# A change to a kernel

A Trainium2 kernel in raw Bass. Each change is traced through the code before it is run; then its result is given, and at the end why.

## The inputs

From the reference program:

~~~python
kernel_name = 'mk_seq_postln_d1_jaxref_r8_d150b4'
~~~

The reference program's inputs, by name, type and shape:

~~~text
L0_attn_x: float32 [16, 512, 128]
L0_attn_gamma: float32 [128]
L0_attn_w_q: float32 [128, 128]
L0_attn_w_kv: float32 [128, 256]
L0_attn_w_out: float32 [128, 128]
L0_ffn_w1_w: float32 [512, 128]
L0_ffn_w1_s: float32 [512]
L0_ffn_w2_w: float32 [512, 128]
L0_ffn_w2_s: float32 [512]
L0_ffn_h1_w: float32 [512, 512]
L0_ffn_h1_s: float32 [512]
L0_ffn_h2_w: float32 [512, 512]
L0_ffn_h2_s: float32 [512]
L0_ffn_w3_w: float32 [128, 512]
L0_ffn_w3_s: float32 [128]
~~~

## The kernel

This version passes the check below. Parts that the changes do not touch are left out, as marked.

~~~python
from contextlib import ExitStack
import concourse.bass as bass
from concourse import mybir
F32 = mybir.dt.float32
F32R = mybir.dt.float32r
ALU = mybir.AluOpType
ACT = mybir.ActivationFunctionType
AX = mybir.AxisListType
P = 128
H, DH = 8, 16
MAIN, REST = 128, 32
FEAT = MAIN + REST
DUP, ONE, PROD8 = 16, 23, 24
LN_EPS, DEN_EPS, NORM_EPS = 1e-5, 1e-5, 1e-12
FRONT, MIDDLE, FFN, TAIL = range(4)
RING = [(what, stage, n % 2) for n, (what, stage) in enumerate((
    ("state", MIDDLE), ("phi8", MIDDLE), ("phi9", MIDDLE), ("stateT", MIDDLE), ("xT", FRONT),
    ("phi0", MIDDLE), ("phi2", MIDDLE), ("qkv0", FRONT), ("phi4", MIDDLE), ("phi6", MIDDLE), ("qkv1", FRONT),
    ("phi1", MIDDLE), ("phi3", MIDDLE), ("qkv2", FRONT), ("phi5", MIDDLE), ("phi7", MIDDLE),
    ("out", MIDDLE), ("qkv3", FRONT)))]
FPS = [(what, stage, n % 4) for n, (what, stage) in enumerate((
    ("a0", FFN), ("b0", FFN), ("a1", FFN), ("b1", FFN), ("a2", FFN), ("b2", FFN), ("a3", FFN), ("b3", FFN),
    ("yT", TAIL), ("two0", FFN), ("two1", FFN), ("two2", FFN), ("two3", FFN),
    ("three0", FFN), ("three1", FFN), ("three2", FFN), ("three3", FFN), ("x1T", MIDDLE), ("y", FFN)))]
def is_positive(count):
    return not isinstance(count, int) or count > 0
def bank_of(table, what):
    return next(b for w, _, b in table if w == what)
def writes_before(table, batches, t, what, bank=None):
    if not isinstance(t, int):
        full = max(stage for _, stage, _ in table)
        per_step = sum(bank in (None, b) for _, _, b in table)
        return per_step * (t - full) + writes_before(table, batches, full, what, bank)
    at = [w for w, _, _ in table].index(what)
    return sum(bank in (None, b) and (step < t or n < at) and 0 <= step - stage < batches
               for step in range(t + 1) for n, (_, stage, b) in enumerate(table))
def build(nc, x, gamma, w_q, w_kv, w_out, w1t, s1, w2t, s2, h1t, hs1, h2t, hs2, w3t, s3, consts, out):
    B, N, D = x.shape
    HID = w1t.shape[1]
    NT = N // P
    KT = HID // P
# ... lines 42 to 44 left out
    with ExitStack() as ctx:
        def sb(name, shape, dt=F32):
            return ctx.enter_context(nc.sbuf_tensor(name, shape, dt))
        def sem(name):
            return ctx.enter_context(nc.semaphore(name))
        ring = ctx.enter_context(nc.psum_tensor("ring", [P, 2, 512], F32))
        acc = ctx.enter_context(nc.psum_tensor("acc", [P, 2, 512], F32))
        fps = ctx.enter_context(nc.psum_tensor("fps", [P, 4, 512], F32))
        w_qkv_raw = sb("w_qkv_raw", [P, 3, P])
        w_qkv = sb("w_qkv", [P, 3, P])
        w_o = sb("w_o", [P, P])
        const = sb("const", [P, P + 4 * DH + NT + 1])
        ident = const[:, 0:P]
        mask = const[:, P:P + 4 * DH].rearrange("p (h e) -> p h e", h=4)
        neg_half = const[:, P + 4 * DH:P + 4 * DH + NT]
        half_c = const[:, P + 4 * DH + NT:]
        col = sb("col", [P, 24])
        gam_c, s3_c = col[:, 0:1], col[:, 1:2]
        s1_c, s2_c, hs1_c, hs2_c = (col[:, 4 * n:4 * n + 4] for n in range(1, 5))
        WN = 2 * HID + 2 * KT * HID + KT * D
        w_hi = sb("w_hi", [P, WN], F32R)
        w_lo = sb("w_lo", [P, WN], F32R)
        o1, o2, oh1, oh2, o3 = 0, HID, 2 * HID, 2 * HID + KT * HID, 2 * HID + 2 * KT * HID
        x_b = [sb(f"x_b{p}", [P, NT, D]) for p in range(2)]
        sq = sb("sq", [P, NT, D])
        ss = sb("ss", [P, NT])
# ... lines 71 to 74 left out
        v_one = sb("v_one", [P, NT, H, 2 * DH])
        phi_k = sb("phi_k", [P, NT, H, FEAT])
# ... lines 77 to 81 left out
        w_main = sb("w_main", [P, 2, 4, 4, DH])
        w_rest = sb("w_rest", [P, 2, 2, 4, DH])
        phiT = sb("phiT", [P, 10, N])
        raw_a = phi_k[:, :, :, :].rearrange("p j h f -> p (j h f)")
        raw_b = phiT[:, :, :].rearrange("p f n -> p (f n)")
        den = sb("den", [P, N])
        rden = sb("rden", [P, N])
        att = sb("att", [P, N])
        x1p = sb("x1p", [P, NT, D])
        stats = sb("stats", [P, NT, 6])
        mv = sb("mv", [P, NT, 2])
        veps = sb("veps", [P, NT])
        rstd = sb("rstd", [P, NT])
        x1 = [sb(f"x1_{p}", [P, NT, D]) for p in range(2)]
        x1T = [sb(f"x1T_{n}", [P, N], F32R) for n in ("hi", "lo")]
        gate = sb("gate", [P, 2, N])
        h32 = sb("h32", [P, 4, N])
        hid = [[sb(f"hid{s}_{n}", [P, KT, N], F32R) for n in ("hi", "lo")] for s in range(2)]
        yT = sb("yT", [P, N])
        z = sb("z", [P, NT, D])
        zstats = sb("zstats", [P, NT, 6])
        zmv = sb("zmv", [P, NT, 2])
        zveps = sb("zveps", [P, NT])
        zrstd = sb("zrstd", [P, NT])
        o_b = sb("o_b", [P, NT, D])
        lo_max = sb("lo_max", [P, 1])
        lo_max1 = sb("lo_max1", [1, 1])
        consts_loaded, qkv_w_loaded, ffn_w_loaded = sem("consts_loaded"), sem("qkv_w_loaded"), sem("ffn_w_loaded")
        x_loaded = [sem(f"x_loaded{p}") for p in range(2)]
        stored = sem("stored")
        consts_set = sem("consts_set")
        lo_max_ready, lo_max_T, lo_max1_ready = sem("lo_max_ready"), sem("lo_max_T"), sem("lo_max1_ready")
        qkv_w_ready, w_hi_ready, w_ready = sem("qkv_w_ready"), sem("w_hi_ready"), sem("w_ready")
        sq_ready, ss_ready, ssc_ready, rn_ready, xn_ready = (
            sem(n) for n in ("sq_ready", "ss_ready", "ssc_ready", "rn_ready", "xn_ready"))
        ring_full = sem("ring_full")
# ... lines 118 to 120 left out
        acc_full = sem("acc_full")
        den_ready, rden_ready, att_ready = sem("den_ready"), sem("rden_ready"), sem("att_ready")
# ... lines 123 to 128 left out
        zmv_ready, zveps_ready, zrstd_ready, out_ready = (
            sem(n) for n in ( "zmv_ready", "zveps_ready", "zrstd_ready", "out_ready"))
        block = ctx.enter_context(nc.Block())
        def steps(eng, step):
            def peeled(t):
                step(t, t % 2, *(0 <= t - stage < B for stage in range(4)))
            for t in range(3):
                peeled(t)
            with eng.Fori(0, B // 2 - 2) as r:
                for half in range(2):
                    step(2 * r + 3 + half, (1 + half) % 2, True, True, True, True)
            for t in range(B - 1, B + 3):
                peeled(t)
        def written(table, t, what):
            return writes_before(table, B, t, what) + 1
        def read(table, t, what):
            return writes_before(table, B, t, what, bank_of(table, what)) + 1
        def is_last(t):
            return isinstance(t, int) and t == B - 1
        @block.sync
        def _(sp):
            sp.dma_start(x_b[0][:, :, :], x_d[0]).then_inc(x_loaded[0], 16)
            sp.dma_start(const[:, :], consts).then_inc(consts_loaded, 16)
            sp.dma_start(gam_c, gamma).then_inc(consts_loaded, 16)
            sp.dma_start(s3_c, s3).then_inc(consts_loaded, 16)
            for c, s in ((s1_c, s1), (s2_c, s2), (hs1_c, hs1), (hs2_c, hs2)):
                sp.dma_start(c, s).then_inc(consts_loaded, 16)
            sp.dma_start(w_qkv_raw[:, 0, :], w_kv[:, 0:P]).then_inc(qkv_w_loaded, 16)
            sp.dma_start(w_qkv_raw[:, 1, :], w_q).then_inc(qkv_w_loaded, 16)
            sp.dma_start(w_qkv_raw[:, 2, :], w_kv[:, P:2 * P]).then_inc(qkv_w_loaded, 16)
            sp.dma_start(w_o[:, :], w_out).then_inc(qkv_w_loaded, 16)
            for o, w, k in ((o1, w1t, 1), (o2, w2t, 1), (oh1, h1t, KT), (oh2, h2t, KT), (o3, w3t, KT)):
                n = w.shape[1]
                raw = raw_b[:, 0:k * n] if o == o3 else raw_a[:, o:o + k * n]
                sp.dma_start(raw.rearrange("p (k n) -> p k n", k=k),
                             w.rearrange("(k p) n -> p k n", p=P)).then_inc(ffn_w_loaded, 16)
            def step(t, par, front, middle, ffn, tail):
                if front and not is_last(t):
                    if middle:
                        sp.wait_ge(ring_free[bank_of(RING, "out")], read(RING, t, "out"))
                    sp.dma_start(x_b[1 - par][:, :, :],
                                 x_d[bass.ds(t + 1, 1)].rearrange("b p j d -> (b p) j d")
                                 ).then_inc(x_loaded[1 - par], 16)
                if tail:
                    sp.wait_ge(out_ready, t - 2)
                    sp.dma_start(out_d[bass.ds(t - 3, 1)].rearrange("b p j d -> (b p) j d"), o_b[:, :, :])\
                        .then_inc(stored, 16)
            steps(sp, step)
            sp.wait_ge(stored, 16 * B)
        @block.tensor
        def _(pe):
            def bank_wait(table, free, t, what):
                before = read(table, t, what) - 1
                if is_positive(before):
                    pe.wait_ge(free[bank_of(table, what)], before)
            def transpose_x(t):
                pe.wait_ge(xn_ready, t + 1)
                bank_wait(RING, ring_free, t, "xT")
                for j in range(NT):
                    mm = nc.tensor.transpose(ring[:, bank_of(RING, "xT"), j * P:(j + 1) * P], xn[:, j, :], ident)
                mm.then_inc(ring_full, 1)
            def project_qkv(t, j):
                if j == 0:
                    pe.wait_ge(ring_free[bank_of(RING, "xT")], read(RING, t, "xT"))
                bank_wait(RING, ring_free, t, f"qkv{j}")
                nc.tensor.matmul(ring[:, bank_of(RING, f"qkv{j}"), 0:3 * P], xnT[:, j * P:(j + 1) * P],
                                 w_qkv[:, :, :].rearrange("p a n -> p (a n)"),
                                 start=True, stop=True).then_inc(ring_full, 1)
            def state(t):
                bank = bank_of(RING, "state")
                bank_wait(RING, ring_free, t, "state")
                for g in range(2):
                    for j in range(NT):
                        if g == 0:
                            pe.wait_ge(phi_k_ready, NT * (t - 1) + j + 1)
                            pe.wait_ge(prod8_ready, NT * (t - 1) + j + 1)
                        for hh in range(4):
                            mm = nc.tensor.matmul(ring[32 * hh:32 * hh + 32, bank, g * FEAT:(g + 1) * FEAT],
# ... lines 207 to 209 left out
            def transpose_state(t):
                pe.wait_ge(ring_free[bank_of(RING, "state")], read(RING, t, "state"))
                bank_wait(RING, ring_free, t, "stateT")
                for g in range(2):
                    mm = nc.tensor.transpose(ring[:, bank_of(RING, "stateT"), g * P:(g + 1) * P],
                                             st[:, g, 0:MAIN], ident)
                mm.then_inc(ring_full, 1)
# ... lines 217 to 245 left out
            def project_out(t):
                pe.wait_ge(att_ready, t)
                bank_wait(RING, ring_free, t, "out")
                for j in range(NT):
                    mm = nc.tensor.matmul(ring[:, bank_of(RING, "out"), j * P:(j + 1) * P],
                                          att[:, j * P:(j + 1) * P], w_o[:, :], start=True, stop=True)
                mm.then_inc(ring_full, 1)
            def transpose_x1(t, par):
                pe.wait_ge(x1_ready, t)
                bank_wait(FPS, f_free, t, "x1T")
                for j in range(NT):
                    mm = nc.tensor.transpose(fps[:, bank_of(FPS, "x1T"), j * P:(j + 1) * P], x1[par][:, j, :], ident)
                mm.then_inc(f_full, 1)
            def product(bank, o, hi, lo, start, stop, with_lo):
                nc.tensor.matmul(fps[:, bank, :], w_hi[:, o:o + P], hi, start=start, stop=False)
                mm = nc.tensor.matmul(fps[:, bank, :], w_hi[:, o:o + P], lo, start=False, stop=stop and not with_lo)
                if with_lo:
                    mm = nc.tensor.matmul(fps[:, bank, :], w_lo[:, o:o + P], hi, start=False, stop=stop)
                return mm
            def layer1(t, m, with_lo):
                for what, o in ((f"a{m}", o1), (f"b{m}", o2)):
                    bank_wait(FPS, f_free, t, what)
                    if what == "a0":
                        pe.wait_ge(f_free[bank_of(FPS, "x1T")], read(FPS, t - 1, "x1T"))
                    product(bank_of(FPS, what), o + m * P, x1T[0][:, :], x1T[1][:, :], True, True, with_lo)\
                        .then_inc(f_full, 1)
            def hidden(t, what, o, wide, src, before, m, with_lo):
                bank_wait(FPS, f_free, t, what)
                for k in range(KT):
                    if m == 0:
                        pe.wait_ge(split_ready, 3 * KT * (t - 2) + before + k + 1)
                    mm = product(bank_of(FPS, what), o + k * wide + m * P, hid[src][0][:, k, :],
                                 hid[src][1][:, k, :], k == 0, k == KT - 1, with_lo)
                mm.then_inc(f_full, 1)
            def layer2(t, m, with_lo):
                hidden(t, f"two{m}", oh1, HID, 0, 0, m, with_lo)
            def layer3(t, m, with_lo):
                hidden(t, f"three{m}", oh2, HID, 1, KT, m, with_lo)
            def layer4(t, with_lo):
                hidden(t, "y", o3, D, 0, 2 * KT, 0, with_lo)
            def transpose_y(t):
                pe.wait_ge(f_free[bank_of(FPS, "y")], read(FPS, t - 1, "y"))
                bank_wait(FPS, f_free, t, "yT")
                for j in range(NT):
                    mm = nc.tensor.transpose(fps[:, bank_of(FPS, "yT"), j * P:(j + 1) * P], yT[:, j * P:(j + 1) * P],
                                             ident)
                mm.then_inc(f_full, 1)
            def program(with_lo):
                def step(t, par, front, middle, ffn, tail):
                    if ffn:
                        layer1(t, 0, with_lo)
# ... lines 297 to 352 left out
                        transpose_x1(t, 1 - par)
                    if ffn:
                        layer4(t, with_lo)
                steps(pe, step)
            pe.wait_ge(consts_loaded, 16 * 7)
            pe.wait_ge(qkv_w_ready, 3)
            pe.wait_ge(qkv_w_loaded, 16 * 4)
            pe.wait_ge(lo_max_ready, 1)
            nc.tensor.transpose(ring[0:1, 0, 0:P], lo_max[:, :], ident).then_inc(lo_max_T, 1)
            pe.wait_ge(lo_max1_ready, 1)
            lo_bits = pe.value_load(lo_max1[:, :].bitcast(mybir.dt.int32))
            with pe.If(lo_bits != 0):
                program(True)
            with pe.Else():
                program(False)
        @block.scalar
        def _(act):
            def square(t, par):
                act.wait_ge(x_loaded[par], 8 * (t + 2 - par))
                if is_positive(t):
                    act.wait_ge(ss_ready, t)
                nc.scalar.activation(sq[:, :, :], x_b[par][:, :, :], ACT.Square).then_inc(sq_ready, 1)
            def ring_copy(t, what, out, in_, scale=1.0, last=True):
                act.wait_ge(ring_full, written(RING, t, what))
                op = nc.scalar.activation(out, in_, ACT.Copy, scale=scale)
                if last:
                    op.then_inc(ring_free[bank_of(RING, what)], 1)
            def copy_qkv(t, j):
                bank = ring[:, bank_of(RING, f"qkv{j}"), :]
                k, q, v = (bank[:, a * P:(a + 1) * P].rearrange("p (h e) -> p h e", e=DH) for a in range(3))
                if is_positive(t) and j == 0:
                    act.wait_ge(phi_q_ready, NT * t)
                    act.wait_ge(prod8_ready, NT * t)
                for src, rest in ((k, phi_k[:, j, :, MAIN:FEAT]), (q, phi_qr[:, j, :, :])):
                    ring_copy(t, f"qkv{j}", rest[:, :, 0:DH], src, last=False)
                    ring_copy(t, f"qkv{j}", rest[:, :, DUP:ONE], src[:, :, 0:ONE - DUP], last=False)
                ring_copy(t, f"qkv{j}", v_one[:, j, :, 0:DH], v)
            def copy_state_T(t):
                src = ring[:, bank_of(RING, "stateT"), 0:2 * P].rearrange("p (c b n e) -> p c b n e", c=4, b=2, n=2)
                for nd in range(2):
                    ring_copy(t, "stateT", w_main[:, nd, :, 0:4:3, :], src[:, :, :, nd, :], half_c, last=(nd == 1))
            def copy_phi_T(t, *tiles):
                for f in tiles:
                    ring_copy(t, f"phi{f}", phiT[:, f, :], ring[:, bank_of(RING, f"phi{f}"), :])
            def x1_hi(t):
                act.wait_ge(f_full, written(FPS, t, "x1T"))
                nc.scalar.activation(x1T[0][:, :], fps[:, bank_of(FPS, "x1T"), :], ACT.Copy).then_inc(x1hi_ready, 1)
            def silu(t, m):
                act.wait_ge(f_full, written(FPS, t, f"a{m}"))
                if m >= 2:
                    act.wait_ge(f_free[bank_of(FPS, f"b{m - 2}")], read(FPS, t, f"b{m - 2}"))
                nc.scalar.activation(gate[:, m % 2, :], fps[:, bank_of(FPS, f"a{m}"), :], ACT.Silu,
                                     scale=s1_c[:, m:m + 1]).then_inc(f_free[bank_of(FPS, f"a{m}")], 1)
            def gelu(t, layer, m):
                what = f"{('two', 'three')[layer]}{m}"
                n = KT * (layer + 1) + m
                act.wait_ge(f_full, written(FPS, t, what))
                act.wait_ge(split_ready, 3 * KT * (t - 2) + n - 3)
                scale = (hs1_c, hs2_c)[layer][:, m:m + 1]
                bank = bank_of(FPS, what)
                nc.scalar.activation(h32[:, n % 4, :], fps[:, bank, :], ACT.Gelu, scale=scale)
                nc.scalar.activation(hid[1 - layer][0][:, m, :], fps[:, bank, :], ACT.Gelu, scale=scale)\
                    .then_inc(f_free[bank], 1)
            def copy_y(t):
                act.wait_ge(f_full, written(FPS, t, "y"))
                nc.scalar.activation(yT[:, :], fps[:, bank_of(FPS, "y"), :], ACT.Copy, scale=s3_c)\
                    .then_inc(f_free[bank_of(FPS, "y")], 1)
            def step(t, par, front, middle, ffn, tail):
                if ffn:
                    silu(t, 0)
                if front:
                    square(t, par)
                if middle:
                    ring_copy(t, "state", st[:, :, :].rearrange("p g f -> p (g f)"),
                              ring[:, bank_of(RING, "state"), 0:2 * FEAT])
                if ffn:
                    silu(t, 1)
                if middle:
                    copy_phi_T(t, 8, 9)
                if ffn:
                    silu(t, 2)
                if middle:
                    copy_state_T(t)
                if front:
                    ring_copy(t, "xT", xnT[:, :], ring[:, bank_of(RING, "xT"), :])
                if ffn:
                    silu(t, 3)
                if middle:
                    copy_phi_T(t, 0, 2)
                if front:
                    copy_qkv(t, 0)
                if middle:
                    copy_phi_T(t, 4, 6)
                if front:
                    copy_qkv(t, 1)
                if ffn:
                    gelu(t, 0, 0)
                if middle:
                    copy_phi_T(t, 1, 3)
                if front:
                    copy_qkv(t, 2)
                if middle:
                    copy_phi_T(t, 5, 7)
                if ffn:
                    gelu(t, 0, 1)
                    gelu(t, 0, 2)
                    gelu(t, 0, 3)
                    gelu(t, 1, 0)
                    gelu(t, 1, 1)
                    gelu(t, 1, 2)
                    gelu(t, 1, 3)
                if front:
                    copy_qkv(t, 3)
                if middle:
                    x1_hi(t)
                if ffn:
                    copy_y(t)
            act.wait_ge(consts_loaded, 16 * 7)
            act.wait_ge(consts_set, 1)
            steps(act, step)
        @block.vector
        def _(dve):
            def sum_squares(t):
                dve.wait_ge(sq_ready, t + 1)
                nc.vector.tensor_reduce(ss[:, :], sq[:, :, :], AX.X, ALU.add).then_inc(ss_ready, 1)
                dve.wait_ge(ss_ready, t + 1)
                if is_positive(t):
                    dve.wait_ge(rn_ready, t)
                nc.vector.tensor_scalar(ssc[:, :], ss[:, :], NORM_EPS ** 2, 1.0 / D, ALU.max, ALU.mult)\
                    .then_inc(ssc_ready, 1)
            def products(rest, out):
                base = rest[:, :, 0:DH]
                part, (hs, hn), (es, en) = base.ap[0], base.ap[1], base.ap[2]
                fixed = bass.AP(base.tensor, base.offset, [part, [hs, hn], [0, 8], [es, en]])
                moved = bass.AP(base.tensor, base.offset, [part, [hs, hn], [1, 8], [es, en]])
                return nc.vector.tensor_tensor(out.rearrange("p h (s e) -> p h s e", e=DH), fixed, moved, ALU.mult)
            def phi_k_main(t, j):
                dve.wait_ge(ring_free[bank_of(RING, f"qkv{j}")], read(RING, t, f"qkv{j}"))
                products(phi_k[:, j, :, MAIN:FEAT], phi_k[:, j, :, 0:MAIN]).then_inc(phi_k_ready, 1)
            def phi_q_main(t, j, middle):
                dve.wait_ge(ring_free[bank_of(RING, f"qkv{j}")], read(RING, t, f"qkv{j}"))
                if middle and j == 0:
                    dve.wait_ge(ring_full, written(RING, t, "phi7"))
                products(phi_qr[:, j, :, :], phi_qm[:, j, :, :]).then_inc(phi_q_ready, 1)
            def rest_T(t):
                dve.wait_ge(ring_free[bank_of(RING, "state")], read(RING, t, "state"))
                if is_positive(t - 1):
                    dve.wait_ge(w_rest_ready, 2 * t - 2)
                for g in range(2):
                    op = nc.vector.transpose(restT[:, g, :, :].rearrange("p n e -> p (n e)"), st[:, g, MAIN:FEAT])
                op.then_inc(restT_ready, 1)
            def normalise(t):
                dve.wait_ge(acc_full, 2 * t - 1)
                nc.vector.tensor_scalar(den[:, :], acc[:, 1, :], DEN_EPS, None, ALU.max).then_inc(den_ready, 1)
                dve.wait_ge(den_ready, t)
                nc.vector.reciprocal(rden[:, :], den[:, :]).then_inc(rden_ready, 1)
                dve.wait_ge(rden_ready, t)
                dve.wait_ge(acc_full, 2 * t)
                nc.vector.tensor_tensor(att[:, :], acc[:, 0, :], rden[:, :], ALU.mult).then_inc(att_ready, 1)
            def norm_scale(n, sm, mv2, rs, s_mv, s_rs, dst, ready):
                dve.wait_ge(s_mv, n + 1)
                dve.wait_ge(s_rs, n + 1)
                for j in range(NT):
                    op = nc.vector.tensor_scalar(dst[:, j, :], sm[:, j, :], mv2[:, j, 0:1], rs[:, j:j + 1],
                                                 ALU.subtract, ALU.mult)
                op.then_inc(ready, 1)
# ... lines 519 to 533 left out
            def sum_z(t, par):
                bank = bank_of(FPS, "yT")
                dve.wait_ge(f_full, written(FPS, t, "yT"))
                nc.vector.tensor_tensor(z[:, :, :].rearrange("p j d -> p (j d)"),
                                        x1[par][:, :, :].rearrange("p j d -> p (j d)"), fps[:, bank, :],
                                        ALU.add).then_inc(f_free[bank], 1)
                dve.wait_ge(f_free[bank], read(FPS, t, "yT"))
                for j in range(NT):
                    nc.vector.bn_stats(zstats[:, j, :], z[:, j, :])
# ... lines 543 to 546 left out
                dve.wait_ge(zmv_ready, t - 2)
                nc.vector.tensor_scalar(zveps[:, :], zmv[:, :, 1], LN_EPS, None, ALU.add).then_inc(zveps_ready, 1)
            def x1_lo(t):
                bank = bank_of(FPS, "x1T")
                dve.wait_ge(x1hi_ready, t)
                nc.vector.tensor_tensor(x1T[1][:, :], fps[:, bank, :], x1T[0][:, :].bitcast(F32),
                                        ALU.subtract).then_inc(f_free[bank], 1)
            def split(n, dst):
                hi, lo = hid[dst][0][:, n % KT, :], hid[dst][1][:, n % KT, :]
                nc.vector.tensor_tensor(lo, h32[:, n % 4, :], hi.bitcast(F32), ALU.subtract).then_inc(split_ready, 1)
            def gated_tile(t, m):
                a, b = f"a{m}", f"b{m}"
                dve.wait_ge(f_full, written(FPS, t, b))
                dve.wait_ge(f_free[bank_of(FPS, a)], read(FPS, t, a))
                nc.vector.scalar_tensor_tensor(out=h32[:, m, :], in0=fps[:, bank_of(FPS, b), :],
                                               scalar=s2_c[:, m:m + 1], in1=gate[:, m % 2, :], op0=ALU.mult,
                                               op1=ALU.mult).then_inc(f_free[bank_of(FPS, b)], 1)
                dve.wait_ge(f_free[bank_of(FPS, b)], read(FPS, t, b))
                nc.vector.tensor_copy(hid[0][0][:, m, :], h32[:, m, :]).then_inc(hi_ready, 1)
                dve.wait_ge(hi_ready, KT * (t - 2) + m + 1)
                split(m, 0)
            def gelu_tile(t, layer, m):
                what = f"{('two', 'three')[layer]}{m}"
                dve.wait_ge(f_free[bank_of(FPS, what)], read(FPS, t, what))
                split(KT * (layer + 1) + m, 1 - layer)
            def step(t, par, front, middle, ffn, tail):
                if ffn:
                    gated_tile(t, 0)
                if front:
                    sum_squares(t)
                if ffn:
                    gated_tile(t, 1)
                if middle:
                    rest_T(t)
                if ffn:
                    gated_tile(t, 2)
                    gated_tile(t, 3)
                if tail:
                    sum_z(t, 1 - par)
                if front:
                    phi_k_main(t, 0)
                if tail:
                    if is_positive(t - 3):
                        dve.wait_ge(stored, 16 * (t - 3))
                    norm_scale(t - 3, z, zmv, zrstd, zmv_ready, zrstd_ready, o_b, out_ready)
                if front:
                    phi_k_main(t, 1)
                if ffn:
                    gelu_tile(t, 0, 0)
                if front:
                    phi_k_main(t, 2)
                if ffn:
                    gelu_tile(t, 0, 1)
                if middle:
                    normalise(t)
                if ffn:
                    gelu_tile(t, 0, 2)
                    gelu_tile(t, 0, 3)
                if front:
                    phi_q_main(t, 0, middle)
                if ffn:
                    gelu_tile(t, 1, 0)
                if middle:
                    sum_x1(t, 1 - par)
                if front:
                    phi_q_main(t, 1, middle)
                if middle:
                    norm_scale(t - 1, x1p, mv, rstd, mv_ready, rstd_ready, x1[1 - par], x1_ready)
                if ffn:
                    gelu_tile(t, 1, 1)
                if front:
                    phi_q_main(t, 2, middle)
                if ffn:
                    gelu_tile(t, 1, 2)
                    gelu_tile(t, 1, 3)
                if middle:
                    x1_lo(t)
                if front:
                    phi_k_main(t, 3)
                    phi_q_main(t, 3, middle)
            dve.wait_ge(consts_loaded, 16 * 7)
            dve.wait_ge(qkv_w_loaded, 16 * 4)
            nc.vector.tensor_scalar(w_qkv[:, 0, :], w_qkv_raw[:, 0, :], gam_c, None, ALU.mult).then_inc(qkv_w_ready, 1)
            nc.vector.tensor_scalar(w_qkv[:, 1, :], w_qkv_raw[:, 1, :], gam_c, DH ** -0.5, ALU.mult, ALU.mult)\
                .then_inc(qkv_w_ready, 1)
            nc.vector.tensor_scalar(w_qkv[:, 2, :], w_qkv_raw[:, 2, :], gam_c, None, ALU.mult).then_inc(qkv_w_ready, 1)
            dve.wait_ge(ffn_w_loaded, 16 * 5)
            for n, (raw, a, b) in enumerate(((raw_b, o3, WN), (raw_a, 0, o3))):
                nc.vector.tensor_copy(w_hi[:, a:b], raw[:, 0:b - a]).then_inc(w_hi_ready, 1)
                dve.wait_ge(w_hi_ready, n + 1)
                nc.vector.tensor_tensor(w_lo[:, a:b], raw[:, 0:b - a], w_hi[:, a:b].bitcast(F32), ALU.subtract)\
                    .then_inc(w_ready, 1)
            dve.wait_ge(w_ready, 2)
            nc.vector.tensor_reduce(lo_max[:, :], w_lo[:, :].bitcast(F32), AX.X, ALU.max, apply_absolute_value=True)\
                .then_inc(lo_max_ready, 1)
            dve.wait_ge(lo_max_T, 1)
            nc.vector.tensor_reduce(lo_max1[:, :], ring[0:1, 0, 0:P], AX.X, ALU.max).then_inc(lo_max1_ready, 1)
            steps(dve, step)
        @block.gpsimd
        def _(pool):
            def normed_x(t, par):
                pool.wait_ge(ssc_ready, t + 1)
                nc.gpsimd.tensor_tensor(rn[:, :], ssc[:, :], neg_half, ALU.pow).then_inc(rn_ready, 1)
                pool.wait_ge(rn_ready, t + 1)
                if is_positive(t):
                    pool.wait_ge(ring_full, written(RING, t - 1, "xT"))
                nc.gpsimd.tensor_tensor(xn[:, :, :], x_b[par][:, :, :],
                                        rn[:, :].unsqueeze(2).to_broadcast([P, NT, D]), ALU.mult)\
                    .then_inc(xn_ready, 1)
            def shift8(t, j):
                pool.wait_ge(ring_free[bank_of(RING, f"qkv{j}")], read(RING, t, f"qkv{j}"))
                for rest in (phi_k[:, j, :, MAIN:FEAT], phi_qr[:, j, :, :]):
                    op = nc.gpsimd.tensor_tensor(rest[:, :, PROD8:PROD8 + 8], rest[:, :, 0:8], rest[:, :, 8:16],
                                                 ALU.mult)
                op.then_inc(prod8_ready, 1)
            def weights_rest(t):
                pool.wait_ge(restT_ready, t)
                if is_positive(t - 1):
                    pool.wait_ge(acc_full, 2 * t - 2)
                for g in range(2):
                    src = restT[:, g, :, :].unsqueeze(2).to_broadcast([P, 2, 4, DH])
                    msk = mask.unsqueeze(1).to_broadcast([P, 2, 4, DH])
                    nc.gpsimd.tensor_tensor(w_rest[:, g, :, :, :], src, msk, ALU.mult).then_inc(w_rest_ready, 1)
            def inv_std(n, var_ready, var, rs, rs_ready):
                pool.wait_ge(var_ready, n + 1)
                nc.gpsimd.tensor_tensor(rs[:, :], var[:, :], neg_half[:, :], ALU.pow).then_inc(rs_ready, 1)
            def step(t, par, front, middle, ffn, tail):
                if front:
                    normed_x(t, par)
                if middle:
                    weights_rest(t)
                if front:
                    shift8(t, 0)
                if tail:
                    inv_std(t - 3, zveps_ready, zveps, zrstd, zrstd_ready)
                if front:
                    shift8(t, 1)
                    shift8(t, 2)
                if middle:
                    inv_std(t - 1, veps_ready, veps, rstd, rstd_ready)
                if front:
                    shift8(t, 3)
            nc.gpsimd.memset(phi_qr[:, :, :, ONE:ONE + 1], 1.0)
            nc.gpsimd.memset(w_main[:, :, :, :, :], 0.0)
            nc.gpsimd.memset(v_one[:, :, :, :], 1.0)
            pool.wait_ge(w_ready, 2)
            nc.gpsimd.memset(phi_k[:, :, :, MAIN + ONE:MAIN + ONE + 1], 1.0).then_inc(consts_set, 1)
            pool.wait_ge(consts_loaded, 16 * 7)
            steps(pool, step)
_F = ["L0_ffn_w1", "L0_ffn_w2", "L0_ffn_h1", "L0_ffn_h2", "L0_ffn_w3"]
def kernel(**inputs):
    import numpy as _np
    import concourse.bacc as _bacc
    from concourse import mybir as _mybir
    from concourse.bass_utils import run_bass_kernel_spmd as _run
    a = {k: _np.ascontiguousarray(v) for k, v in inputs.items()}
    data = {
        "x": a["L0_attn_x"], "gamma": a["L0_attn_gamma"].reshape(-1, 1),
        "w_q": a["L0_attn_w_q"], "w_kv": a["L0_attn_w_kv"], "w_out": a["L0_attn_w_out"],
    }
    for name in _F:
        data[name + "_w"] = _np.ascontiguousarray(a[name + "_w"].T)
        data[name + "_s"] = _np.ascontiguousarray(a[name + "_s"].reshape(-1, 128).T)
    row = _np.arange(128)
    used = (row % 32 < DUP) | (row % 32 >= ONE)
    head = (row[:, None] // 32 == _np.arange(4)[None, :]) & used[:, None]
    data["consts"] = _np.concatenate([
        _np.eye(128), _np.repeat(head, DH, axis=1), _np.full((128, 4), -0.5), _np.where(row < DH, 0.5, 1.0)[:, None],
    ], axis=1).astype(_np.float32)
    nc = _bacc.Bacc("TRN2", target_bir_lowering=False, num_devices=1)
    arrays, args = {}, []
    for name, arr in data.items():
        arrays[f"in_{name}"] = arr
        args.append(nc.dram_tensor(f"in_{name}", arr.shape, _mybir.dt.from_np(arr.dtype), kind="ExternalInput").ap())
    args.append(nc.dram_tensor("out_0", data["x"].shape, _mybir.dt.float32, kind="ExternalOutput").ap())
    build(nc, *args)
    r = _run(nc, [arrays], core_ids=[0])
    return r.results[0]["out_0"]
~~~

## The check

Each version is built for the chip and then run in the instruction-level simulator with its race detector on. The run must end, and the outputs must be finite and agree with the reference within bounds. A version can fail by a data race, a semaphore race, a deadlock, NaN or inf, wrong values, a read of memory that it has not written, or a refusal by the build. The simulator fills memory that was never written with NaN and refuses most reads of bytes that still belong to an earlier tile.

## Change 1, to the kernel above

~~~diff
--- before.py
+++ after.py
@@ -34,7 +34,7 @@
     at = [w for w, _, _ in table].index(what)
     return sum(bank in (None, b) and (step < t or n < at) and 0 <= step - stage < batches
                for step in range(t + 1) for n, (_, stage, b) in enumerate(table))
-def build(nc, x, gamma, w_q, w_kv, w_out, w1t, s1, w2t, s2, h1t, hs1, h2t, hs2, w3t, s3, consts, out):
+def build(nc, x, w_q, w_kv, w_out, w1t, w2t, h1t, h2t, w3t, scales, consts, out):
     B, N, D = x.shape
     HID = w1t.shape[1]
     NT = N // P
@@ -58,13 +58,16 @@
         mask = const[:, P:P + 4 * DH].rearrange("p (h e) -> p h e", h=4)
         neg_half = const[:, P + 4 * DH:P + 4 * DH + NT]
         half_c = const[:, P + 4 * DH + NT:]
-        col = sb("col", [P, 24])
+        col = sb("col", [P, 2 + 4 * KT])
         gam_c, s3_c = col[:, 0:1], col[:, 1:2]
-        s1_c, s2_c, hs1_c, hs2_c = (col[:, 4 * n:4 * n + 4] for n in range(1, 5))
-        WN = 2 * HID + 2 * KT * HID + KT * D
+        s1_c, s2_c, hs1_c, hs2_c = (col[:, 2 + KT * n:2 + KT * (n + 1)] for n in range(4))
+        o1, o2, o3 = 0, HID, 2 * HID
+        oh1 = o3 + KT * D
+        oh2 = oh1 + KT * HID
+        WN = oh2 + KT * HID
+        w_parts = ((0, oh1), (oh1, oh2), (oh2, WN))
         w_hi = sb("w_hi", [P, WN], F32R)
         w_lo = sb("w_lo", [P, WN], F32R)
-        o1, o2, oh1, oh2, o3 = 0, HID, 2 * HID, 2 * HID + KT * HID, 2 * HID + 2 * KT * HID
         x_b = [sb(f"x_b{p}", [P, NT, D]) for p in range(2)]
         sq = sb("sq", [P, NT, D])
         ss = sb("ss", [P, NT])
@@ -82,11 +85,8 @@
         w_main = sb("w_main", [P, 2, 4, 4, DH])
         w_rest = sb("w_rest", [P, 2, 2, 4, DH])
         phiT = sb("phiT", [P, 10, N])
-        raw_a = phi_k[:, :, :, :].rearrange("p j h f -> p (j h f)")
-        raw_b = phiT[:, :, :].rearrange("p f n -> p (f n)")
-        den = sb("den", [P, N])
-        rden = sb("rden", [P, N])
-        att = sb("att", [P, N])
+        wide = sb("wide", [P, 4 * N])
+        den, rden, att, yT = (wide[:, n * N:(n + 1) * N] for n in range(4))
         x1p = sb("x1p", [P, NT, D])
         stats = sb("stats", [P, NT, 6])
         mv = sb("mv", [P, NT, 2])
@@ -94,24 +94,29 @@
         rstd = sb("rstd", [P, NT])
         x1 = [sb(f"x1_{p}", [P, NT, D]) for p in range(2)]
         x1T = [sb(f"x1T_{n}", [P, N], F32R) for n in ("hi", "lo")]
-        gate = sb("gate", [P, 2, N])
+        gate_z = sb("gate_z", [P, 3 * N])
+        gate = gate_z[:, 0:2 * N].rearrange("p (g n) -> p g n", g=2)
+        z = gate_z[:, 2 * N:].rearrange("p (j d) -> p j d", j=NT)
         h32 = sb("h32", [P, 4, N])
         hid = [[sb(f"hid{s}_{n}", [P, KT, N], F32R) for n in ("hi", "lo")] for s in range(2)]
-        yT = sb("yT", [P, N])
-        z = sb("z", [P, NT, D])
         zstats = sb("zstats", [P, NT, 6])
         zmv = sb("zmv", [P, NT, 2])
         zveps = sb("zveps", [P, NT])
         zrstd = sb("zrstd", [P, NT])
         o_b = sb("o_b", [P, NT, D])
+        w_raw = [gate_z[:, :], h32[:, :, :].rearrange("p k n -> p (k n)"), wide[:, :]]
+        lo_maxes = sb("lo_maxes", [P, 3])
         lo_max = sb("lo_max", [P, 1])
         lo_max1 = sb("lo_max1", [1, 1])
-        consts_loaded, qkv_w_loaded, ffn_w_loaded = sem("consts_loaded"), sem("qkv_w_loaded"), sem("ffn_w_loaded")
+        consts_loaded, scales_loaded = sem("consts_loaded"), sem("scales_loaded")
+        qkv_w_loaded, w_out_loaded = sem("qkv_w_loaded"), sem("w_out_loaded")
+        ffn_w_loaded = [sem(f"ffn_w_loaded{n}") for n in range(3)]
         x_loaded = [sem(f"x_loaded{p}") for p in range(2)]
         stored = sem("stored")
         consts_set = sem("consts_set")
-        lo_max_ready, lo_max_T, lo_max1_ready = sem("lo_max_ready"), sem("lo_max_T"), sem("lo_max1_ready")
-        qkv_w_ready, w_hi_ready, w_ready = sem("qkv_w_ready"), sem("w_hi_ready"), sem("w_ready")
+        qkv_w_ready, w_hi_ready, w_lo_ready = sem("qkv_w_ready"), sem("w_hi_ready"), sem("w_lo_ready")
+        lo_maxes_ready, lo_max_ready, lo_max_T, lo_max1_ready = (
+            sem(n) for n in ("lo_maxes_ready", "lo_max_ready", "lo_max_T", "lo_max1_ready"))
         sq_ready, ss_ready, ssc_ready, rn_ready, xn_ready = (
             sem(n) for n in ("sq_ready", "ss_ready", "ssc_ready", "rn_ready", "xn_ready"))
         ring_full = sem("ring_full")
@@ -129,41 +134,38 @@
         zmv_ready, zveps_ready, zrstd_ready, out_ready = (
             sem(n) for n in ( "zmv_ready", "zveps_ready", "zrstd_ready", "out_ready"))
         block = ctx.enter_context(nc.Block())
-        def steps(eng, step):
-            def peeled(t):
-                step(t, t % 2, *(0 <= t - stage < B for stage in range(4)))
-            for t in range(3):
-                peeled(t)
+        def peeled(step, t):
+            step(t, t % 2, *(0 <= t - stage < B for stage in range(4)))
+        def steps_from_2(eng, step):
+            peeled(step, 2)
             with eng.Fori(0, B // 2 - 2) as r:
                 for half in range(2):
                     step(2 * r + 3 + half, (1 + half) % 2, True, True, True, True)
             for t in range(B - 1, B + 3):
-                peeled(t)
+                peeled(step, t)
         def written(table, t, what):
             return writes_before(table, B, t, what) + 1
         def read(table, t, what):
             return writes_before(table, B, t, what, bank_of(table, what)) + 1
-        def is_last(t):
-            return isinstance(t, int) and t == B - 1
+        def is_step(t, n):
+            return isinstance(t, int) and t == n
         @block.sync
         def _(sp):
             sp.dma_start(x_b[0][:, :, :], x_d[0]).then_inc(x_loaded[0], 16)
             sp.dma_start(const[:, :], consts).then_inc(consts_loaded, 16)
-            sp.dma_start(gam_c, gamma).then_inc(consts_loaded, 16)
-            sp.dma_start(s3_c, s3).then_inc(consts_loaded, 16)
-            for c, s in ((s1_c, s1), (s2_c, s2), (hs1_c, hs1), (hs2_c, hs2)):
-                sp.dma_start(c, s).then_inc(consts_loaded, 16)
-            sp.dma_start(w_qkv_raw[:, 0, :], w_kv[:, 0:P]).then_inc(qkv_w_loaded, 16)
-            sp.dma_start(w_qkv_raw[:, 1, :], w_q).then_inc(qkv_w_loaded, 16)
-            sp.dma_start(w_qkv_raw[:, 2, :], w_kv[:, P:2 * P]).then_inc(qkv_w_loaded, 16)
-            sp.dma_start(w_o[:, :], w_out).then_inc(qkv_w_loaded, 16)
-            for o, w, k in ((o1, w1t, 1), (o2, w2t, 1), (oh1, h1t, KT), (oh2, h2t, KT), (o3, w3t, KT)):
-                n = w.shape[1]
-                raw = raw_b[:, 0:k * n] if o == o3 else raw_a[:, o:o + k * n]
-                sp.dma_start(raw.rearrange("p (k n) -> p k n", k=k),
-                             w.rearrange("(k p) n -> p k n", p=P)).then_inc(ffn_w_loaded, 16)
+            sp.dma_start(col[:, :], scales).then_inc(scales_loaded, 16)
+            sp.dma_start(w_qkv_raw[:, 0:2, :].rearrange("p a n -> p (a n)"), w_kv).then_inc(qkv_w_loaded, 16)
+            sp.dma_start(w_qkv_raw[:, 2, :], w_q).then_inc(qkv_w_loaded, 16)
+            sp.dma_start(w_o[:, :], w_out).then_inc(w_out_loaded, 16)
+            def load_ffn_weights():
+                for part, weights in enumerate((((o1, w1t), (o2, w2t), (o3, w3t)), ((oh1, h1t),), ((oh2, h2t),))):
+                    for o, w in weights:
+                        k, n = w.shape[0] // P, w.shape[1]
+                        at = o - w_parts[part][0]
+                        sp.dma_start(w_raw[part][:, at:at + k * n].rearrange("p (k n) -> p k n", k=k),
+                                     w.rearrange("(k p) n -> p k n", p=P)).then_inc(ffn_w_loaded[part], 16)
             def step(t, par, front, middle, ffn, tail):
-                if front and not is_last(t):
+                if front and not is_step(t, B - 1):
                     if middle:
                         sp.wait_ge(ring_free[bank_of(RING, "out")], read(RING, t, "out"))
                     sp.dma_start(x_b[1 - par][:, :, :],
@@ -173,7 +175,10 @@
                     sp.wait_ge(out_ready, t - 2)
                     sp.dma_start(out_d[bass.ds(t - 3, 1)].rearrange("b p j d -> (b p) j d"), o_b[:, :, :])\
                         .then_inc(stored, 16)
-            steps(sp, step)
+            peeled(step, 0)
+            load_ffn_weights()
+            peeled(step, 1)
+            steps_from_2(sp, step)
             sp.wait_ge(stored, 16 * B)
         @block.tensor
         def _(pe):
@@ -290,7 +295,7 @@
                     mm = nc.tensor.transpose(fps[:, bank_of(FPS, "yT"), j * P:(j + 1) * P], yT[:, j * P:(j + 1) * P],
                                              ident)
                 mm.then_inc(f_full, 1)
-            def program(with_lo):
+            def steps_with(with_lo):
                 def step(t, par, front, middle, ffn, tail):
                     if ffn:
                         layer1(t, 0, with_lo)
@@ -353,18 +358,20 @@
                         transpose_x1(t, 1 - par)
                     if ffn:
                         layer4(t, with_lo)
-                steps(pe, step)
-            pe.wait_ge(consts_loaded, 16 * 7)
-            pe.wait_ge(qkv_w_ready, 3)
-            pe.wait_ge(qkv_w_loaded, 16 * 4)
+                return step
+            pe.wait_ge(consts_loaded, 16)
+            pe.wait_ge(qkv_w_ready, 2)
+            peeled(steps_with(False), 0)
+            pe.wait_ge(w_out_loaded, 16)
+            peeled(steps_with(False), 1)
             pe.wait_ge(lo_max_ready, 1)
-            nc.tensor.transpose(ring[0:1, 0, 0:P], lo_max[:, :], ident).then_inc(lo_max_T, 1)
+            nc.tensor.transpose(fps[0:1, 3, 0:P], lo_max[:, :], ident).then_inc(lo_max_T, 1)
             pe.wait_ge(lo_max1_ready, 1)
             lo_bits = pe.value_load(lo_max1[:, :].bitcast(mybir.dt.int32))
             with pe.If(lo_bits != 0):
-                program(True)
+                steps_from_2(pe, steps_with(True))
             with pe.Else():
-                program(False)
+                steps_from_2(pe, steps_with(False))
         @block.scalar
         def _(act):
             def square(t, par):
@@ -379,7 +386,7 @@
                     op.then_inc(ring_free[bank_of(RING, what)], 1)
             def copy_qkv(t, j):
                 bank = ring[:, bank_of(RING, f"qkv{j}"), :]
-                k, q, v = (bank[:, a * P:(a + 1) * P].rearrange("p (h e) -> p h e", e=DH) for a in range(3))
+                k, v, q = (bank[:, a * P:(a + 1) * P].rearrange("p (h e) -> p h e", e=DH) for a in range(3))
                 if is_positive(t) and j == 0:
                     act.wait_ge(phi_q_ready, NT * t)
                     act.wait_ge(prod8_ready, NT * t)
@@ -417,6 +424,10 @@
                 act.wait_ge(f_full, written(FPS, t, "y"))
                 nc.scalar.activation(yT[:, :], fps[:, bank_of(FPS, "y"), :], ACT.Copy, scale=s3_c)\
                     .then_inc(f_free[bank_of(FPS, "y")], 1)
+            def weights_hi(part):
+                act.wait_ge(ffn_w_loaded[part], 16 * (3 if part == 0 else 1))
+                a, b = w_parts[part]
+                nc.scalar.activation(w_hi[:, a:b], w_raw[part][:, 0:b - a], ACT.Copy).then_inc(w_hi_ready, 1)
             def step(t, par, front, middle, ffn, tail):
                 if ffn:
                     silu(t, 0)
@@ -425,6 +436,9 @@
                 if middle:
                     ring_copy(t, "state", st[:, :, :].rearrange("p g f -> p (g f)"),
                               ring[:, bank_of(RING, "state"), 0:2 * FEAT])
+                if is_step(t, 1):
+                    for part in range(3):
+                        weights_hi(part)
                 if ffn:
                     silu(t, 1)
                 if middle:
@@ -467,9 +481,12 @@
                     x1_hi(t)
                 if ffn:
                     copy_y(t)
-            act.wait_ge(consts_loaded, 16 * 7)
             act.wait_ge(consts_set, 1)
-            steps(act, step)
+            peeled(step, 0)
+            act.wait_ge(consts_loaded, 16)
+            peeled(step, 1)
+            act.wait_ge(scales_loaded, 16)
+            steps_from_2(act, step)
         @block.vector
         def _(dve):
             def sum_squares(t):
@@ -569,6 +586,16 @@
                 what = f"{('two', 'three')[layer]}{m}"
                 dve.wait_ge(f_free[bank_of(FPS, what)], read(FPS, t, what))
                 split(KT * (layer + 1) + m, 1 - layer)
+            def weights_lo(part):
+                a, b = w_parts[part]
+                dve.wait_ge(w_hi_ready, part + 1)
+                nc.vector.tensor_tensor(w_lo[:, a:b], w_raw[part][:, 0:b - a], w_hi[:, a:b].bitcast(F32),
+                                        ALU.subtract).then_inc(w_lo_ready, 1)
+            def weights_lo_max(part):
+                a, b = w_parts[part]
+                dve.wait_ge(w_lo_ready, part + 1)
+                nc.vector.tensor_reduce(lo_maxes[:, part:part + 1], w_lo[:, a:b].bitcast(F32), AX.X, ALU.max,
+                                        apply_absolute_value=True).then_inc(lo_maxes_ready, 1)
             def step(t, par, front, middle, ffn, tail):
                 if ffn:
                     gated_tile(t, 0)
@@ -578,6 +605,9 @@
                     gated_tile(t, 1)
                 if middle:
                     rest_T(t)
+                if is_step(t, 1):
+                    weights_lo(0)
+                    weights_lo(1)
                 if ffn:
                     gated_tile(t, 2)
                     gated_tile(t, 3)
@@ -591,14 +621,25 @@
                     norm_scale(t - 3, z, zmv, zrstd, zmv_ready, zrstd_ready, o_b, out_ready)
                 if front:
                     phi_k_main(t, 1)
+                if is_step(t, 1):
+                    weights_lo(2)
                 if ffn:
                     gelu_tile(t, 0, 0)
                 if front:
                     phi_k_main(t, 2)
+                if is_step(t, 1):
+                    weights_lo_max(0)
+                    weights_lo_max(1)
                 if ffn:
                     gelu_tile(t, 0, 1)
+                if is_step(t, 1):
+                    dve.wait_ge(w_lo_ready, 3)
                 if middle:
                     normalise(t)
+                if is_step(t, 1):
+                    weights_lo_max(2)
+                    dve.wait_ge(lo_maxes_ready, 3)
+                    nc.vector.tensor_reduce(lo_max[:, :], lo_maxes[:, :], AX.X, ALU.max).then_inc(lo_max_ready, 1)
                 if ffn:
                     gelu_tile(t, 0, 2)
                     gelu_tile(t, 0, 3)
@@ -624,24 +665,17 @@
                 if front:
                     phi_k_main(t, 3)
                     phi_q_main(t, 3, middle)
-            dve.wait_ge(consts_loaded, 16 * 7)
-            dve.wait_ge(qkv_w_loaded, 16 * 4)
-            nc.vector.tensor_scalar(w_qkv[:, 0, :], w_qkv_raw[:, 0, :], gam_c, None, ALU.mult).then_inc(qkv_w_ready, 1)
-            nc.vector.tensor_scalar(w_qkv[:, 1, :], w_qkv_raw[:, 1, :], gam_c, DH ** -0.5, ALU.mult, ALU.mult)\
+            dve.wait_ge(scales_loaded, 16)
+            dve.wait_ge(qkv_w_loaded, 16 * 2)
+            nc.vector.tensor_scalar(w_qkv[:, 0:2, :], w_qkv_raw[:, 0:2, :], gam_c, None, ALU.mult)\
                 .then_inc(qkv_w_ready, 1)
-            nc.vector.tensor_scalar(w_qkv[:, 2, :], w_qkv_raw[:, 2, :], gam_c, None, ALU.mult).then_inc(qkv_w_ready, 1)
-            dve.wait_ge(ffn_w_loaded, 16 * 5)
-            for n, (raw, a, b) in enumerate(((raw_b, o3, WN), (raw_a, 0, o3))):
-                nc.vector.tensor_copy(w_hi[:, a:b], raw[:, 0:b - a]).then_inc(w_hi_ready, 1)
-                dve.wait_ge(w_hi_ready, n + 1)
-                nc.vector.tensor_tensor(w_lo[:, a:b], raw[:, 0:b - a], w_hi[:, a:b].bitcast(F32), ALU.subtract)\
-                    .then_inc(w_ready, 1)
-            dve.wait_ge(w_ready, 2)
-            nc.vector.tensor_reduce(lo_max[:, :], w_lo[:, :].bitcast(F32), AX.X, ALU.max, apply_absolute_value=True)\
-                .then_inc(lo_max_ready, 1)
+            nc.vector.tensor_scalar(w_qkv[:, 2, :], w_qkv_raw[:, 2, :], gam_c, DH ** -0.5, ALU.mult, ALU.mult)\
+                .then_inc(qkv_w_ready, 1)
+            peeled(step, 0)
+            peeled(step, 1)
             dve.wait_ge(lo_max_T, 1)
-            nc.vector.tensor_reduce(lo_max1[:, :], ring[0:1, 0, 0:P], AX.X, ALU.max).then_inc(lo_max1_ready, 1)
-            steps(dve, step)
+            nc.vector.tensor_reduce(lo_max1[:, :], fps[0:1, 3, 0:P], AX.X, ALU.max).then_inc(lo_max1_ready, 1)
+            steps_from_2(dve, step)
         @block.gpsimd
         def _(pool):
             def normed_x(t, par):
@@ -686,14 +720,14 @@
                     inv_std(t - 1, veps_ready, veps, rstd, rstd_ready)
                 if front:
                     shift8(t, 3)
+            nc.gpsimd.memset(v_one[:, :, :, :], 1.0)
+            nc.gpsimd.memset(phi_k[:, :, :, MAIN + ONE:MAIN + ONE + 1], 1.0)
             nc.gpsimd.memset(phi_qr[:, :, :, ONE:ONE + 1], 1.0)
-            nc.gpsimd.memset(w_main[:, :, :, :, :], 0.0)
-            nc.gpsimd.memset(v_one[:, :, :, :], 1.0)
-            pool.wait_ge(w_ready, 2)
-            nc.gpsimd.memset(phi_k[:, :, :, MAIN + ONE:MAIN + ONE + 1], 1.0).then_inc(consts_set, 1)
-            pool.wait_ge(consts_loaded, 16 * 7)
-            steps(pool, step)
-_F = ["L0_ffn_w1", "L0_ffn_w2", "L0_ffn_h1", "L0_ffn_h2", "L0_ffn_w3"]
+            nc.gpsimd.memset(w_main[:, :, :, :, :], 0.0).then_inc(consts_set, 1)
+            pool.wait_ge(consts_loaded, 16)
+            peeled(step, 0)
+            peeled(step, 1)
+            steps_from_2(pool, step)
 def kernel(**inputs):
     import numpy as _np
     import concourse.bacc as _bacc
@@ -701,12 +735,12 @@
     from concourse.bass_utils import run_bass_kernel_spmd as _run
     a = {k: _np.ascontiguousarray(v) for k, v in inputs.items()}
     data = {
-        "x": a["L0_attn_x"], "gamma": a["L0_attn_gamma"].reshape(-1, 1),
-        "w_q": a["L0_attn_w_q"], "w_kv": a["L0_attn_w_kv"], "w_out": a["L0_attn_w_out"],
+        "x": a["L0_attn_x"], "w_q": a["L0_attn_w_q"], "w_kv": a["L0_attn_w_kv"], "w_out": a["L0_attn_w_out"],
     }
-    for name in _F:
-        data[name + "_w"] = _np.ascontiguousarray(a[name + "_w"].T)
-        data[name + "_s"] = _np.ascontiguousarray(a[name + "_s"].reshape(-1, 128).T)
+    for name in ("w1", "w2", "h1", "h2", "w3"):
+        data[name] = _np.ascontiguousarray(a[f"L0_ffn_{name}_w"].T)
+    columns = [a["L0_attn_gamma"]] + [a[f"L0_ffn_{name}_s"] for name in ("w3", "w1", "w2", "h1", "h2")]
+    data["scales"] = _np.concatenate([c.reshape(-1, 128).T for c in columns], axis=1)
     row = _np.arange(128)
     used = (row % 32 < DUP) | (row % 32 >= ONE)
     head = (row[:, None] // 32 == _np.arange(4)[None, :]) & used[:, None]
~~~

### Trace

1. Hunks in order.
- `build` takes one `scales` tensor; `col` becomes [P, 18]; offsets become `o3`=1024, `oh1`, `oh2`; `w_parts` is new.
- `den, rden, att, yT` become views of `wide`; `gate, z` views of `gate_z`; `w_raw` aliases `gate_z`, `h32`, `wide`. New: `lo_maxes` and several semaphores.
- `steps` splits into `peeled` and `steps_from_2`.
- SP: `w_kv` in one DMA (order k, v, q); FFN weights load between steps 0 and 1.
- PE: steps 0 and 1 run before the branch; the `lo_max` transpose goes to `fps` bank 3.
- ACT: `k, v, q`; `weights_hi` in step 1; prologue waits moved.
- DVE: `weights_lo`, `weights_lo_max` in step 1; prologue cut.
- Pool: memsets reordered, `w_ready` wait gone. Host builds `scales`.

2. Shapes. N=512 (bank width), NT=4, D=128, KT=4, HID=512. `oh1` = 1024+512 = 1536, `oh2` = 3584, WN = 5632 as before. Parts are 1536, 2048, 2048 wide; `gate_z` is 1536, `h32` 2048, `wide` 2048. In part 0, `at` is 0, 512, 1024, each 512 long. `scales` has 1+1+16 = 18 columns in the order gamma, w3, w1, w2, h1, h2, which matches the `col` slices. SBUF falls by 24 bytes in `col` and grows by 12 in `lo_maxes`. `w_qkv` slots 0:2 are k, v and slot 2 is q with `DH ** -0.5`; `copy_qkv` unpacks `k, v, q` in that order.

3. Is the F32R output of `weights_hi` legal on ACT? `x1_hi` and `gelu` write F32R tiles from ACT with PSUM input; here the input is SBUF float32, which the Trainium skill's ScalarE activation tables page allows for an ACTIVATE. `w_lo` = raw − hi holds under either rounding.

4. Load counts. `consts_loaded` 16, `scales_loaded` 16, `qkv_w_loaded` 32, `w_out_loaded` 16, `ffn_w_loaded` 48/16/16. Every wait asks for the full count. `qkv_w_ready` has two increments and PE waits for 2. `project_out(1)` follows `w_out_loaded`. ACT first reads `half_c` in step 1, after `consts_loaded`, and the scales in step 2, after `scales_loaded`.

5. Raw weights against the first users of their aliases.
- `den`, `rden`, `att`: `normalise(1)` follows `dve.wait_ge(w_lo_ready, 3)`, and `weights_lo(2)` waited `w_hi_ready` 3, which sits behind the DMA wait. Closed.
- `gate`, `h32`, `yT` on ACT, step 2: `silu(2, 0)` waits `f_full` from `layer1(2, 0)`, which PE issues after `lo_max1_ready`; DVE raises that after passing `w_lo_ready` 3.
- `h32` in `gated_tile(2, ·)` and `z` in step 3 are on DVE behind the same wait.
- `w_hi`/`w_lo` reads on PE come after `lo_max_ready`, which follows `lo_maxes_ready` 3.

6. Deadlock in step 1? ACT's `weights_hi` needs only SP's loads, issued straight after step 0's DMA with no wait. DVE's `weights_lo(0)` needs only ACT, whose earlier instructions `square(1)` and the state copy need step 0 work. PE's `lo_max_ready` is raised inside DVE step 1; DVE's `x1_lo(1)` needs `transpose_x1(1)`, which precedes the `lo_max` transpose. No cycle appears in the printed lines.

7. `fps` bank 3. "x1T" is entry 17, bank 1; step 1 writes only that bank. The transpose into bank 3 is read after `lo_max_T`, and the next write ("b1", step 2) follows `lo_max1_ready`. It does not touch `f_full` or `f_free`, so those counts stand.

8. The x prefetch guard: `if middle: sp.wait_ge(ring_free[bank_of(RING, "out")], read(RING, t, "out"))`. "out" is entry 16, bank 0. In step 0 only FRONT entries count: bank 0 has "xT" (4) and "qkv1" (10), so 2. In step 1 all nine even entries count, and "out" is the ninth: `read(RING, 1, "out")` = 2+8+1 = 11. The wait is unchanged and covers `x_b[0]`.

`square` waits `x_loaded[par]` ≥ 8(t+2−par): t=0 gives 16, t=1 gives 16 on `x_loaded[1]`, t=2 gives 32. The loads keep their order per semaphore.

9. Pool memsets: is `consts_set` on the last one enough? Four memsets on disjoint bytes, all 128 partitions; only the `w_main` one increments. ACT waits `consts_set` 1, then `copy_qkv(0, j)` writes `v_one[:, j, :, 0:DH]` over the first memset. The GPSIMD Engine Reference page of the Trainium skill says each core serves its own 16 partitions and starts the next instruction when it has finished its share of the previous one, and that completion needs the writes landed on all eight cores. The old code also put `v_one` before the signalling memset. PE reads the ONE columns only behind ACT copies that follow `consts_set`. The removed `w_ready` wait protected `raw_a`, which no longer exists.

10. Waits lost with the old prologue. Formerly DVE began step 0 after `lo_max_T`, PE after `lo_max1_ready`, ACT after `consts_set`. Which first-trip accesses leaned on them?
- `w_main` memset against `copy_state_T(1)`: `consts_set`.
- `w_qkv_raw` read on DVE: `qkv_w_loaded` 32; `gam_c`: `scales_loaded`.
- Pool's `neg_half` and `mask`: `consts_loaded`.
- `phiT` and `phi_k` no longer hold weights.
- DVE's `s2_c`: `scales_loaded` in its prologue.
- DVE reads of `const`: none printed.

11. Semaphore ambiguity. `w_hi_ready` has one producer, ACT, three increments; the Trainium skill's PSUM page calls the ScalarE and VectorE queues strict FIFO, and `weights_lo(part)` waits part+1. `w_lo_ready` increments come from DVE alone: `weights_lo_max(0)` waits 1, `(1)` waits 2, then 3 twice. The three DMAs on `ffn_w_loaded[0]` are awaited only at 48. `weights_lo(0)` and `(1)` write disjoint ranges of `w_lo`; the `lo_maxes` columns are disjoint and read after `lo_maxes_ready` 3.

12. PE branch. Steps 0 and 1 have `ffn` false (0 ≤ t−2 fails), so `with_lo=False` there changes nothing. Both arms then run steps 2, the loop from 3, and B−1 to B+2, the same sequence as before. `is_step(t, 1)` is false for register `t`. `lo_max` is still the absolute maximum over all 5632 columns.

13. The bodies of apply_main, apply_rest, state, sum_x1, transpose_phi and the PE step are partly left out and are not assessed.

14. Weighing. No printed access is left unordered, and no count is out of reach. The riskiest new access is `normalise(1)` writing `den` over part 2's raw weights in `wide`, closed by `dve.wait_ge(w_lo_ready, 3)`; next is `silu(2, 0)` over `gate_z`, closed through `pe.wait_ge(lo_max1_ready, 1)`. The remaining doubts are a build objection to float32 raw data or ACT rounding feeding `w_hi`, and an unseen line. The version is expected to pass.

Verdict before the run: it passes the check (chance of passing: 77 in 100).

### Result

The version passed the check.

## Why change 1 passed

A near version failed with a data race:

~~~text
RaceCondition: Single-core race (core 0)
WRITE(wide) without proper synchronization with prior op READ(wide) which is DVE instruction #21, but this WRITE is only synchronized with DVE instructions through #18.
Prior Instruction I-4968 : DVE TensorTensor wait:S[w_hi_ready]>=3 out=[dt.float32r@w_lo_set+3584:[[5632, 128], [1, 2048]]] in=[dt.float32@wide_set:[[2048, 128], [1, 2048]], dt.float32@w_hi_set+3584:[[5632, 128], [1, 2048]]] op=AluOpType.subtract  update:S[w_lo_ready]++1
[cut]
~~~

From that version to this one:

~~~diff
--- before.py
+++ after.py
@@ -633,4 +633,6 @@
                 if ffn:
                     gelu_tile(t, 0, 1)
+                if is_step(t, 1):
+                    dve.wait_ge(w_lo_ready, 3)
                 if middle:
                     normalise(t)
~~~

The change stages the raw FFN weights in working buffers: `w_raw[2]` is `wide`, whose first N columns are also `den`. In step 1 DVE reads all 2048 columns of `wide` in `weights_lo(2)`, and later in the same step `normalise(1)` writes `den`, `rden` and `att` over them.

The message's prior instruction I-4968 is `weights_lo(2)`: it waits `w_hi_ready>=3`, writes `w_lo` at 3584 (`oh2`) and reads `wide`. It is DVE instruction #21. Counting DVE instructions from 1 in the printed order, two prologue scalings and ten in step 0 give 12; step 1 then puts `weights_lo(1)` at 18 and `weights_lo(2)` at 21. Without the added line, the last wait on `w_lo_ready` before `normalise(1)` is the 2 in `weights_lo_max(1)`, which matches "through #18". The write is cut from the message; it is likely the `tensor_scalar` into `den`.

`dve.wait_ge(w_lo_ready, 3)` waits for the completion of that read before the overwrite. The deciding rule comes from the message: the detector demands a wait or an explicit drain between a VectorE read and a later VectorE write of the same bytes. Whether the unordered write would do harm on the chip was not run. The earlier kernel staged weights in `phi_k` and `phiT`, guarded by `w_ready` 2.

The trace in hindsight. Steps 5 and 14 decided it: they named `normalise(1)` writing `den` over part 2's raw weights and the closing line `dve.wait_ge(w_lo_ready, 3)`, the same line whose absence gave the near version's race. The pass settles, for the build and the simulator, the doubts over ACT writing F32R `w_hi` from float32 SBUF data and over an unseen line. Steps 6 and 7 rested on the partly left-out PE step, and step 8's claim that the "out" wait covers `x_b[0]` rested on the left-out body of `sum_x1`. Step 9 partly leaned on the old code's memset order.

To carry over. When raw weights are staged in a buffer that a later stage reuses, find the last read of the staged bytes and the first write under the new name. Check that a wait that proves that read complete comes before the write, also when both run on VectorE, where an explicit drain between them serves too.
